# A change to a kernel

A Trainium2 kernel in raw Bass. Each change is traced through the code before it is run; then its result is given, and at the end why.

## The inputs

From the reference program:

~~~python
kernel_name = 'mk_audio_tower_d2_tok_audfeat512_r4_019aff'
~~~

The reference program's inputs, by name, type and shape:

~~~text
x: float32 [32, 500, 64]
L0_tok_weight: float32 [128, 192]
L0_tok_bias: float32 [1, 128]
L0_attn_theta_log: float32 [256]
L0_attn_nu_log: float32 [256]
L0_attn_gamma_log: float32 [256]
L0_attn_B_re: float32 [256, 128]
L0_attn_B_im: float32 [256, 128]
L0_attn_C_re: float32 [128, 256]
L0_attn_C_im: float32 [128, 256]
L0_attn_D: float32 [128, 128]
L0_ffn_gate_weight: float32 [16, 128]
L0_ffn_w1: float32 [16, 512, 128]
L0_ffn_w2: float32 [16, 128, 512]
L1_attn_Wq: float32 [128, 128]
L1_attn_Wk: float32 [128, 128]
L1_attn_Wv: float32 [128, 128]
L1_attn_Wo: float32 [128, 128]
L1_attn_idx_sample: int32 [38]
L1_ffn_w1: float32 [64, 128, 256]
L1_ffn_b1: float32 [64, 256]
L1_ffn_w2: float32 [64, 256, 128]
L1_ffn_b2: float32 [64, 128]
L1_ffn_router_w: float32 [128, 64]
L1_ffn_router_b: float32 [64]
~~~

## The kernel

This version passes the check below. Parts that the changes do not touch are left out, as marked.

~~~python
from contextlib import ExitStack
import concourse.bass as bass
from concourse import mybir
ALU = mybir.AluOpType
ACT = mybir.ActivationFunctionType
X = mybir.AxisListType.X
F32 = mybir.dt.float32
F16 = mybir.dt.float16
BF16 = mybir.dt.bfloat16
I32 = mybir.dt.int32
U32 = mybir.dt.uint32
B, L, D = 32, 166, 128
T = B * L
HALF = L // 2
NT = 2 * B
CH = 2 * L
NC = T // CH
# ... lines 18 to 22 left out
FC = FF0 // 128
E1, FF1, TOP1 = 64, 256, 42
HC = FF1 // 128
NH, DH = 8, 16
# ... lines 27 to 29 left out
GE, NG = 16, 4
TW, CW = 128, 384
NTW, NCW = 42, 14
# ... lines 33 to 36 left out
ST = 384
NST = (2 * T + E0 * (ST - 1)) // ST
SHARE = 1.0 / 64
SENT = -2.0e38
MARK = -3.0e38
CUT = -2.5e38
WARM = 8
EPS = 1e-5
SCL = 256.0
ROUND = 12582912.0
LOG2E = 1.4426950408889634
LN2_HI, LN2_LO = 0.693359375, -2.12194440e-4
INV2PI = 0.15915494309189535
PI2_A, PI2_B = 6.28125, 0.0019350051879882812
PI2_C = 6.283185307179586 - 6.28125 - 0.0019350051879882812
def chunk(c):
    return bass.ts(c, CH)
class Kernel:
# ... lines 55 to 63 stand in the diff
GC = GB * LC
TIMES = LC + STEP - 1
TABLE_ANGLE = 60
class RecurrenceTables:
    def __init__(self, nc, k, ctx):
        def sb(name, shape, dt=F32):
            return ctx.enter_context(nc.sbuf_tensor(f"lru_{name}", shape, dt))
        self.nc, self.k = nc, k
        self.steps = [0]
        self.par = sb("par", [128, 3, 2])
        self.w_b = sb("w_b", [128, 2, HID])
        self.w_cr = sb("w_cr", [128, 2, 2, 128])
        self.w_d = sb("w_d", [128, 128])
        self.ex = sb("ex", [128, 7, 4])
        self.bits = sb("bits", [128, 4], I32)
# ... lines 79 to 111 left out
        g = self.nc.gpsimd
        g.iota(self.time[:, 0:LC], [[STEP, LC]], base=STEP, channel_multiplier=0,
               allow_small_or_imprecise_dtypes=True).then_inc(self.time_made, 1)
        g.iota(self.time[:, LC:], [[1, STEP - 1]], base=1, channel_multiplier=0,
               allow_small_or_imprecise_dtypes=True).then_inc(self.time_made, 1)
    def pool_diagonals(self, pool, ident):
        pool.wait_ge(self.factors_made, 1)
        shape = [128, 2 * STEP, 128]
        for m in range(2):
            factor = self.factor[:, m, :, 0:STEP]
            for p in range(2):
                self.nc.gpsimd.tensor_tensor(self.on_diag[:, m, p], ident.unsqueeze(1).broadcast_to([128, STEP, 128]),
                                             factor[:, p].unsqueeze(2).broadcast_to([128, STEP, 128]), ALU.mult).then_inc(self.diag_made, 1)
    def pe_turn_inputs(self, pe):
# ... lines 126 to 139 stand in the diff
    def act_sines(self, act):
        act.wait_ge(self.step, TABLE_ANGLE)
        self.nc.scalar.activation(self.ang[:, 1], self.ang[:, 0], ACT.Sin).then_inc(self.sine, 1)
        self.nc.scalar.activation(self.ang[:, 2], self.ang[:, 0], ACT.Sin, scale=0.5).then_inc(self.sine, 1)
    def dve_tables(self, dve, made, count):
        par, ex, bits, mag, ph = self.par, self.ex, self.bits, self.mag, self.ph
        time, ang, decay, powers, factor = self.time, self.ang, self.decay, self.powers, self.factor
        n = self.steps
        v = self.nc.vector
        def step(ins):
            n[0] += 1
            ins.then_inc(self.step, 1)
            dve.wait_ge(self.step, n[0])
        def exponential(out, x, cols):
# ... lines 154 to 167 left out
        def wrapped(x, work, turns):
            step(v.tensor_scalar(work, turns, INV2PI, ROUND, ALU.mult, ALU.add))
            step(v.tensor_scalar(work, work, ROUND, None, ALU.subtract))
            for part in (PI2_A, PI2_B, PI2_C):
                step(v.scalar_tensor_tensor(x, work, -part, x, ALU.mult, ALU.add))
# ... lines 173 to 197 left out
        dve.wait_ge(made, count)
# ... lines 199 to 232 left out
class Tokens:
    MADE = 8
    PARTS = ((0, 1), (1, 2), (2, 4), (4, 8), (8, 12), (12, 16))
    def __init__(self, nc, k, ctx, tables):
        self.nc, self.k, self.tables = nc, k, tables
# ... lines 238 to 241 left out
        self.x_in = [k.semaphore(f"tok_x_in{p}") for p in range(len(self.PARTS))]
# ... lines 243 to 245 left out
        self.made = k.semaphore("const_made")
    def sync(self, sp):
        a = self.k.a
        self.tables.sync_parameters(sp)
        sp.dma_start(self.wt[:], a["w_tok"]).then_inc(self.w_in, 16)
        sp.dma_start(self.bs[:], a["bias"]).then_inc(self.w_in, 16)
        for p, (start, end) in enumerate(self.PARTS):
            cols = slice(start * CH, end * CH)
            sp.dma_start(self.xs[:, :, cols], a["x"][:, :, cols]).then_inc(self.x_in[p], 16)
        self.tables.sync_weights(sp)
    def pool(self, pool):
        g, k, blank, made = self.nc.gpsimd, self.k, self.blank, self.made
        self.tables.pool_time()
        g.memset(k.ident[:], 0.0).then_inc(blank, 1)
        g.memset(k.h[:, T:TP], 0.0).then_inc(made, 1)
        g.memset(k.sel[:], 0.0).then_inc(blank, 1)
# ... lines 262 to 269 left out
        g.affine_select(out=k.sel[:], in_=k.sel[:], compare_op=ALU.not_equal, fill=1.0 / SCL, base=0,
# ... lines 271 to 274 left out
        g.affine_select(out=k.sel[:], in_=k.sel[:], compare_op=ALU.not_equal, fill=1.0 / SCL, base=-E1,
# ... lines 276 to 278 left out
        pool.wait_ge(made, self.MADE)
    def pe(self, pe):
        k = self.k
        pe.wait_ge(self.w_in, 32)
        for p, (start, end) in enumerate(self.PARTS):
            pe.wait_ge(self.x_in[p], 16)
            for c in range(start, end):
                if c >= 4:
                    pe.wait_ge(self.h_ready, c - 3)
                for q in range(2):
                    last = self.nc.tensor.matmul(k.bank[:, c % 4, 0:CH], self.wt[:, q, :], self.xs[:, q, c * CH:(c + 1) * CH],
                                                 start=(q == 0), stop=(q == 1))
                last.then_inc(self.prod, 1)
        pe.wait_ge(self.made, self.MADE)
        self.tables.pe_turn_inputs(pe)
        pe.wait_ge(self.h_ready, NC)
    def act(self, act):
        k = self.k
        act.wait_ge(self.w_in, 32)
        for c in range(NC):
# ... lines 299 to 306 stand in the diff
        self.nc, self.k = nc, k
        self.width, self.tile, self.count, self.first = width, tile, count, first
        self.per = width // tile
        self.tiles = count * self.per
        if sq is None:
            sq = ctx.enter_context(nc.sbuf_tensor(f"{name}_sq", [128, DEEP, width], F32))
        self.sq = sq
        if st is None:
            st = ctx.enter_context(nc.sbuf_tensor(f"{name}_st", [tile, 4, self.tiles], F32))
        self.st = st
        self.mean = k.semaphore(f"{name}_mean")
        self.centred = k.semaphore(f"{name}_centred")
        self.squared = k.semaphore(f"{name}_squared")
        self.var = k.semaphore(f"{name}_variance")
        self.root = k.semaphore(f"{name}_root")
# ... lines 322 to 327 left out
    def columns(self, part):
        cut = self.first * self.per
        return slice(cut, self.tiles) if part else slice(0, cut)
    def variances(self, part):
        return self.k.bank[0:self.tile, 6 + part, self.columns(part)]
    def pe_means(self, pe, c, j):
        k = self.k
        pe.wait_ge(self.centred, c + 1)
        self.nc.tensor.matmul(k.bank[:, j, 0:self.width], k.mean_w[:], k.h[:, self.span(c)], start=True,
                              stop=True).then_inc(self.mean, 1)
    def pe_squares(self, pe, c, j, part):
        k, tile = self.k, self.tile
        if not isinstance(c, int) or c + AHEAD < self.count:
            self.pe_means(pe, c + AHEAD, (j + AHEAD) % DEEP)
        pe.wait_ge(self.squared, c + 1)
        for q in range(self.per):
# ... lines 344 to 353 stand in the diff
                self.pe_squares(pe, DEEP * i + j, j, 0)
        for c in range(looped * DEEP, self.count - 1):
            self.pe_squares(pe, c, c % DEEP, self.part_of(c))
        pe.wait_ge(self.centred, self.count + DEEP)
    def pe_last(self, pe):
        self.pe_squares(pe, self.count - 1, (self.count - 1) % DEEP, 1)
    def centre(self, dve, c, j):
        k = self.k
        dve.wait_ge(self.mean, c + 1)
        self.nc.vector.tensor_tensor(k.hc[:, self.span(c)], k.h[:, self.span(c)], k.bank[:, j, 0:self.width],
                                     ALU.subtract).then_inc(self.centred, 1)
    def dve_begin(self, dve, part):
        dve.wait_ge(self.var, (self.count if part else self.first) + DEEP)
        self.nc.vector.tensor_scalar(self.st[:, 0, self.columns(part)], self.variances(part), EPS, None,
                                     ALU.add).then_inc(self.step, 1)
    def dve_end(self, dve, part):
        v, st, step, at, n = self.nc.vector, self.st, self.step, self.columns(part), 5 * part
        dve.wait_ge(self.root, part + 1)
# ... lines 372 to 380 left out
    def dve_most(self, dve, between=None):
# ... lines 382 to 386 left out
        for c in range(looped * DEEP, self.count):
# ... lines 388 to 398 left out
    def act_root(self, act, part):
        act.wait_ge(self.step, 5 * part + 1)
        at = self.columns(part)
        self.nc.scalar.activation(self.st[:, 1, at], self.st[:, 0, at], ACT.Sqrt).then_inc(self.root, 1)
    def act_most(self, act, table):
# ... lines 404 to 408 left out
        for c in range(looped * DEEP, self.count):
# ... lines 410 to 412 left out
def recurrence(nc, k, tables, tokens):
    a = k.a
    with ExitStack() as ctx:
        def sb(name, shape, dt=F32):
            return ctx.enter_context(nc.sbuf_tensor(f"lru_{name}", shape, dt))
        def sem(name):
            return k.semaphore(f"lru_{name}")
        w_out, w_in, lags, decay, b_turned, on_diag = (tables.w_out, tables.w_in, tables.lags, tables.decay, tables.b_turned,
                                                       tables.on_diag)
        NGR = B // GB
        PERG = NC // NGR
# ... lines 424 to 432 left out
        piece = E0 * FF0 // NC
# ... lines 434 to 437 left out
        stats = Statistics(nc, k, ctx, "n1", CH, HALF, NC, NC // 2,
# ... lines 439 to 449 left out
        turned = sem("ends_turned")
# ... lines 451 to 464 left out
        def _(sp):
            tokens.sync(sp)
            sp.wait_ge(zeros_made, 1)
            sp.dma_start(k.slots.rearrange("(p n) d -> p n d", p=128),
                         zeros[:].unsqueeze(1).broadcast_to([128, NST * ST // 128, 2 * 128])).then_inc(k.zeroed, 16)
            for p in range(NC):
# ... lines 471 to 475 left out
        def _(pool):
            g = nc.gpsimd
            def diagonal(c):
                pool.wait_ge(stats.ready, stats.part_of(c) + 1)
                if c >= 2:
                    pool.wait_ge(spread, c - 1)
                g.tensor_tensor(diag[:, c % 2], k.ident[:, 0:HALF].unsqueeze(1).broadcast_to([128, 4, HALF]),
                                k.rstd[:, 4 * c:4 * c + 4].unsqueeze(2).broadcast_to([128, 4, HALF]),
                                ALU.mult).then_inc(diag_ready, 1)
            tokens.pool(pool)
            g.memset(zeros[:], 0.0).then_inc(zeros_made, 1)
            tables.pool_diagonals(pool, k.ident[:])
            for c in range(NC):
                diagonal(c)
        @block.scalar
# ... lines 491 to 497 stand in the diff
                sc.activation(w_in[:, p].rearrange("p q m d -> p q (m d)"), k.bank[:, 2 + 2 * p:4 + 2 * p, :], ACT.Copy).then_inc(in_ready, 1)
            def widen(n):
                j, cols = n % 2, slice(n * piece, (n + 1) * piece)
                act.wait_ge(raw_in[j], 16 * (n // 2 + 1))
                sc.activation(w0_first[:, cols], wst[:, j, :], ACT.Copy).then_inc(w_high, 1)
                if n >= 2:
                    act.wait_ge(k.w0_split, n - 1)
                sc.activation(wide[:, j], wst[:, j, :], ACT.Copy, scale=1.0 / SHARE).then_inc(w_wide, 1)
            act.wait_ge(lag_product, 1)
            sc.activation(lags[:].rearrange("p j d -> p (j d)"), k.bank[:, 6, :], ACT.Copy).then_inc(lag_ready, 1)
            for n in range(NC):
                widen(n)
        @block.vector
        def _(dve):
            v = nc.vector
            cos, sin = tables.ang[:, 2], tables.ang[:, 1]
# ... lines 514 to 529 left out
            def state_part(g, p):
# ... lines 531 to 535 left out
                v.tensor_tensor(by_step(va[:]), pair, tab(cos, p), ALU.mult).then_inc(turned, 1)
                v.tensor_tensor(by_step(vb[:]), pair, tab(sin, p), ALU.mult).then_inc(turned, 1)
                dve.wait_ge(turned, 2 * m + 2)
# ... lines 539 to 569 left out
            tables.dve_tables(dve, tokens.made, tokens.MADE)
            v.memset(ut[:], 0.0).then_inc(blank, 1)
            v.memset(state_of[:, :, :, :, :, 0:1], 0.0).then_inc(blank, 1)
            def between(c):
                if c == stats.first:
                    tables.dve_factors(dve)
# ... lines 576 to 583 left out
            tables.dve_out_tables(dve)
# ... lines 585 to 608 left out
        def _(pe):
# ... lines 610 to 616 left out
            def in_tables(p):
                for q, factors in enumerate((((0, 0), (2, 1)), ((0, 1), (1, 0)))):
                    for n, (part, m) in enumerate(factors):
                        last = t.matmul(k.bank[:, 2 + 2 * p + q, :], b_turned[:, p, part],
                                        on_diag[:, m, p].rearrange("p i d -> p (i d)"), start=(n == 0), stop=(n == 1))
                last.then_inc(in_product, 1)
            def lag_tables():
                products = [(p, part) for p in range(2) for part in range(2)]
                for n, (p, part) in enumerate(products):
                    last = t.matmul(k.bank[:, 6, :], b_turned[:, p, part], w_out[:, 0:STEP, p, part], start=(n == 0), stop=(n == 3))
                    if n == 0:
                        t.matmul(k.bank[:, 6, 0:128], k.ident[:], tables.w_d[:], start=False, stop=False)
                last.then_inc(lag_product, 1)
            def step_ends(g):
                pe.wait_ge(u_ready, PERG * (g + 1))
                for p in range(2):
                    if g:
                        pe.wait_ge(turned, 2 * (2 * (g - 1) + p) + 2)
# ... lines 635 to 639 left out
                                            start=(i == 0), stop=(i == STEP - 1))
                    last.then_inc(ends, 1)
            def output(g, i):
                n = STEP * g + i
                if n >= 2:
                    pe.wait_ge(y_added, n - 1)
                bank = k.bank[:, 6 + i % 2, 0:GC]
                for j in range(i + 1):
                    t.matmul(bank, lags[:, j], ut[:, g % UB, i - j], start=(j == 0), stop=False)
                for p in range(2):
                    if i == 0:
                        pe.wait_ge(state, 2 * (2 * g + p) + 2)
                    for q in range(2):
                        last = t.matmul(bank, w_out[:, i + 1, p, q], state_of[:, g % 2, p, q, :, 0:LC], start=False,
# ... lines 654 to 660 stand in the diff
            pe.wait_ge(tables.done, 4)
            pe.wait_ge(tables.diag_made, 4)
            for p in range(2):
                in_tables(p)
                spread_rstd(2 + p)
            step_ends(0)
            for c in range(PERG, 2 * PERG):
                spread_rstd(c)
            pe.wait_ge(tables.out_made, 8)
            lag_tables()
            step_ends(1)
            pe.wait_ge(lag_ready, 1)
            for g in range(NGR):
                if g + 2 < NGR:
# ... lines 675 to 709 left out
def first_mixture(nc, k):
    a = k.a
    with ExitStack() as ctx:
        def sb(name, shape, dt=F32):
            return ctx.enter_context(nc.sbuf_tensor(f"m0_{name}", shape, dt))
        def sem(name):
            return k.semaphore(f"m0_{name}")
        BIG = float(1 << 20)
        RING, SETS, PARTS = 6, 4, 2
        FP = FC // PARTS
# ... lines 720 to 724 left out
        rows = sb("rows", [128, NTW, E0 + 8])
        left = sb("left", [128, NTW, E0 + 8])
# ... lines 727 to 731 left out
        before = sb("before", [128, 128], F16)
# ... lines 733 to 735 left out
        place = sb("place", [128, E0, NTW])
        absent = sb("absent", [128, E0, NTW])
        edge = sb("edge", [128, E0, NTW])
        few = sb("few", [128, 8, E0])
        spot = sb("spot", [128, 2, NTW])
        slot = sb("slot", [128, 2, NTW], U32)
        line = sb("line", [128, NST])
        tile_no = sb("tile_no", [128, 1])
        past = sb("past", [128, NST, E0 - 1])
        owner = sb("owner", [128, NST])
        owner_i = sb("owner_i", [1, NST], I32)
        owned = sb("owned", [NST, 2, E0])
        part = sb("part", [128, NST, FC])
        part_t = sb("part_t", [NST, FC * 128])
# ... lines 750 to 755 stand in the diff
        gate_in = sem("gate_in")
        cleared = sem("outputs_cleared")
        made = sem("made")
        scaled = sem("rstd_scaled")
        product = sem("token_product")
        first = sem("token_first")
        second = sem("token_second")
        s = sem("routing_step")
        expd = sem("exp_ready")
        counted = sem("counted")
        ranked = sem("ranked")
        slots = sem("slots_ready")
        shared = sem("weights_ready")
        owners = sem("owners_ready")
        turned = sem("weights_turned")
        rt_ready = sem("rt_ready")
        sent = sem("rows_sent")
        x_in = [sem(f"x_in{p}") for p in range(RING)]
# ... lines 774 to 779 stand in the diff
        gathered = sem("expert_gathered")
        y_ready = sem("y_ready")
        y_kept = sem("y_kept")
        out = sem("out_ready")
        added = sem("out_added")
        block = ctx.enter_context(nc.Block())
        w0 = k.weights[:, 0].rearrange("p a b -> p (a b)")
        w0_parts = w0[:, 0:E0 * FF0], w0[:, E0 * FF0:]
        w2 = k.w0_down.rearrange("p (e f d) -> p e f d", e=E0, f=FC)
        def span(c):
            return slice(c * CW, (c + 1) * CW)
        def token_banks(b):
            return k.bank[:, b % 4, 0:3 * (128 + E0)].rearrange("p (n d) -> p n d", n=3)
        def set_banks(j):
            return k.bank[:, FP * (j % SETS):FP * (j % SETS) + FP, 0:ST]
# ... lines 795 to 797 left out
        def _(sp):
# ... lines 799 to 801 left out
            for j in range(NST):
                if j >= RING:
                    sp.wait_ge(up, PARTS * (j - RING + 1))
                sp.dma_start_transpose(xt[:, j % RING], k.slots[j * ST:(j + 1) * ST, :]).then_inc(x_in[j % RING], 16)
            late.sync_kept(sp)
        @block.gpsimd
        def _(pool):
# ... lines 809 to 811 left out
            g.memset(going[:], 1.0).then_inc(made, 1)
            g.memset(hsum[:], 0.0).then_inc(made, 1)
            g.memset(ym[:], 0.0).then_inc(cleared, 1)
            g.iota(line[:], [[1, NST]], base=0, channel_multiplier=0, allow_small_or_imprecise_dtypes=True).then_inc(made, 1)
            g.iota(tile_no[:], [[0, 1]], base=0, channel_multiplier=1, allow_small_or_imprecise_dtypes=True).then_inc(made, 1)
            pool.wait_ge(made, 6)
            g.memset(going[:, :, 0:1], 0.0).then_inc(made, 1)
            g.affine_select(out=before[:], in_=before[:], compare_op=ALU.is_ge, fill=0.0, base=-1,
                            pattern=[[1, 128]], channel_multiplier=-1).then_inc(made, 1)
            pool.wait_ge(k.zeroed, 16)
            pool.wait_ge(second, NCW)
            pool.wait_ge(slots, 1)
            for n in range(NTW):
                rows_n = min(TW, T - n * TW)
# ... lines 826 to 831 stand in the diff
            sc.activation(gi[:, 0:128], k.ident[:], ACT.Copy).then_inc(gate_in, 1)
            stats.act_most(act, 4)
            for b in range(NCW):
                if b == 1:
                    stats.act_root(act, 1)
                if b in (0, stats.first):
                    p = stats.part_of(b)
                    act.wait_ge(stats.ready, p + 1)
                    sc.activation(scale[:, stats.columns(p)], k.rstd[:, stats.columns(p)], ACT.Copy,
                                  scale=1.0 - SHARE).then_inc(scaled, 1)
                    act.wait_ge(scaled, p + 1)
                act.wait_ge(product, b + 1)
                for q in range(3):
                    n = 3 * b + q
                    last = sc.activation(u_tok[:, n, 0], token_banks(b)[:, q, 0:128], ACT.Identity, scale=scale[:, n:n + 1])
                last.then_inc(first, 1)
            act.wait_ge(s, 2)
            sc.activation(gap[:], gap[:], ACT.Exp).then_inc(expd, 1)
            for c in range(NCW):
                for i in (2 * c, 2 * c + 1):
                    late.act_piece(act, i)
# ... lines 853 to 861 stand in the diff
            n = [0]
            def link(ins):
                n[0] += 1
                ins.then_inc(s, 1)
                dve.wait_ge(s, n[0])
            def wide(t):
                return t.unsqueeze(2).broadcast_to([128, NTW, E0])
            v.memset(rows[:, :, E0:], SENT)
            stats.dve_most(dve)
            stats.dve_begin(dve, 1)
            for b in range(NCW):
                if b == 1:
                    stats.dve_end(dve, 1)
                if b in (0, stats.first):
# ... lines 876 to 878 left out
                v.tensor_tensor(rows[:, tiles, 0:E0], token_banks(b)[:, :, 128:], k.rstd[:, tiles].unsqueeze(2).broadcast_to([128, 3, E0]),
# ... lines 880 to 886 left out
            for m in range(NTW):
                last = v.max(top[:, m], rows[:, m])
            link(last)
            v.tensor_tensor(gap[:], rows[:, :, 0:E0], wide(top[:, :, 0]), ALU.subtract).then_inc(s, 1)
            n[0] += 1
            link(v.memset(top[:, :, 2:8], SENT))
            for m in range(NTW):
                last = v.match_replace(left[:, m], top[:, m], rows[:, m], MARK)
            link(last)
            by_tile = mask[:].rearrange("p e n -> p n e")
            link(v.tensor_scalar(by_tile, left[:, :, 0:E0], CUT, None, ALU.is_le))
# ... lines 898 to 909 left out
            count, whole, ends, start = few[:, 0], few[:, 1], few[:, 2], few[:, 3]
            v.tensor_tensor(halves(place[:]), halves(upto[:]), totals, ALU.subtract)
            link(v.tensor_scalar(whole, upto[:, :, NTW - 1], 1.0 / ST, 0.5 - 0.5 / ST, ALU.mult, ALU.add))
# ... lines 913 to 917 left out
            link(v.scalar_tensor_tensor(place[:], start.unsqueeze(2).broadcast_to([128, E0, NTW]), float(ST), place[:], ALU.mult,
# ... lines 919 to 923 left out
            v.tensor_reduce(spot[:, 0], edge[:].rearrange("p e n -> p n e"), X, ALU.min)
            link(v.tensor_reduce(spot[:, 1], place[:].rearrange("p e n -> p n e"), X, ALU.max))
            v.tensor_copy(slot[:], spot[:]).then_inc(slots, 1)
            link(v.tensor_reduce(tot[:, 0], gap[:], X, ALU.add))
            link(v.reciprocal(tot[:, 1], tot[:, 0]))
            v.tensor_tensor(wt[:], gap[:], wide(tot[:, 1]), ALU.mult).then_inc(shared, 1)
            for i in range(late.count // 2):
                late.dve_piece(dve, i)
            link(v.tensor_tensor(past[:], line[:].unsqueeze(2).broadcast_to([128, NST, E0 - 1]),
                                 ends[:, 0:E0 - 1].unsqueeze(1).broadcast_to([128, NST, E0 - 1]), ALU.is_ge))
            link(v.tensor_reduce(owner[:], past[:], X, ALU.add))
            v.tensor_copy(owner_i[:], owner[0:1]).then_inc(owners, 1)
            v.tensor_scalar(count, upto[:, :, NTW - 1], 1.0, None, ALU.max)
            v.tensor_scalar(owned[:, 0], ends[0:NST], tile_no[0:NST, 0:1], None, ALU.is_gt)
            v.tensor_scalar(owned[:, 1], start[0:NST], tile_no[0:NST, 0:1], None, ALU.is_le).then_inc(s, 1)
            n[0] += 1
            dve.wait_ge(s, n[0])
            link(v.tensor_tensor(owned[:, 0], owned[:, 0], owned[:, 1], ALU.mult))
            link(v.reciprocal(few[:, 4], count))
# ... lines 943 to 951 stand in the diff
            v.tensor_copy(hsum[:, :, 0:E0 * E0:E0 + 1], k.bank[:, 1, 0:FC * E0].rearrange("p (f e) -> p f e", f=FC)).then_inc(gathered, 1)
            dve.wait_ge(cleared, 1)
            dve.wait_ge(y_ready, 1)
            v.tensor_copy(ym[0:E0], k.bank[0:E0, 7, 0:128]).then_inc(y_kept, 1)
            for c in range(NCW):
                dve.wait_ge(out, c + 1)
                v.tensor_tensor(k.h[:, span(c)], k.h[:, span(c)], k.bank[:, c % 4, 0:CW], ALU.add).then_inc(added, 1)
        @block.tensor
        def _(pe):
            t = nc.tensor
            stats.pe_most(pe)
            stats.pe_last(pe)
            pe.wait_ge(gate_in, 17)
            for b in range(NCW):
# ... lines 966 to 976 left out
            last.then_inc(ranked, 1)
            pe.wait_ge(shared, 1)
            for c in range(NCW):
                if c >= 4:
                    pe.wait_ge(rt_ready, c - 3)
                for q in range(3):
                    last = t.transpose(k.bank[0:E0, c % 4, q * TW:(q + 1) * TW], wt[:, 3 * c + q], k.ident[:])
                last.then_inc(turned, 1)
            pe.wait_ge(rt_ready, NCW)
            pe.wait_ge(owners, 1)
            pe.wait_ge(k.w0_split, NC)
            for j in range(NST):
                pe.wait_ge(x_in[j % RING], 16 * (j // RING + 1))
                expert = pe.value_load(owner_i[0:1, j:j + 1], min_val=0, max_val=E0 - 1)
# ... lines 991 to 1004 stand in the diff
            pe.wait_ge(parts_kept, 1)
            for f in range(FC):
                last = t.matmul(k.bank[:, 1, f * E0:(f + 1) * E0], part_t[:, f * 128:(f + 1) * 128], owned[:, 0], start=True, stop=True)
            last.then_inc(by_expert, 1)
            pe.wait_ge(gathered, 1)
            for f in range(FC):
                for x in range(E0):
                    last = t.matmul(k.bank[0:E0, 7, 0:128], hsum[:, f, x * E0:(x + 1) * E0], w2[:, x, f, :],
                                    start=(x == 0 and f == 0), stop=(x == E0 - 1 and f == FC - 1))
            last.then_inc(y_ready, 1)
            pe.wait_ge(y_kept, 1)
            for c in range(NCW):
                if c >= 4:
                    pe.wait_ge(added, c - 3)
                t.matmul(k.bank[:, c % 4, 0:CW], ym[:], k.hc[:, span(c)], start=True, stop=True).then_inc(out, 1)
class Choice:
    def __init__(self, nc, k, ctx):
# ... lines 1022 to 1027 left out
        self.count = sb("count", [128, L])
# ... lines 1029 to 1033 left out
        self.turned = k.semaphore("ch_counts_turned")
# ... lines 1035 to 1057 left out
    def dve_number(self, dve, g):
        v = self.nc.vector
        if g:
            dve.wait_ge(self.turned, g)
        self.link(dve, v.tensor_scalar(self.chosen[:], self.cand[:, 0:L], CUT, None, ALU.is_le))
        self.link(dve, v.tensor_tensor_scan(self.count[:], self.k.ones[:, 0:1].broadcast_to([128, L]), self.chosen[:], 0.0,
                                            ALU.mult, ALU.add))
        v.tensor_tensor(self.count[:], self.count[:], self.chosen[:], ALU.mult).then_inc(self.counted, 1)
        dve.wait_ge(self.counted, g + 1)
        v.tensor_copy(self.rank[:, g], self.count[:]).then_inc(self.kept, 1)
    def pe_counts(self, pe, g, cols):
        pe.wait_ge(self.counted, g + 1)
        for half in range(2):
            last = self.nc.tensor.transpose(self.k.bank[0:HALF, 6, cols + half * 128:cols + (half + 1) * 128],
                                            self.count[:, half * HALF:(half + 1) * HALF], self.k.ident[:])
        last.then_inc(self.turned, 1)
    def dve_keep(self, dve, g, cols):
        dve.wait_ge(self.turned, g + 1)
        self.nc.vector.tensor_copy(self.rank_t[:, :, g * 128:(g + 1) * 128],
                                   self.k.bank[0:HALF, 6, cols:cols + 256].rearrange("p (a b) -> p a b", a=2)).then_inc(self.kept, 1)
def sparse_attention(nc, k):
    a = k.a
    with ExitStack() as ctx:
        def sb(name, shape, dt=F32):
            return ctx.enter_context(nc.sbuf_tensor(f"at_{name}", shape, dt))
        def sem(name):
            return k.semaphore(f"at_{name}")
# ... lines 1085 to 1097 left out
        made = sem("made")
        step = sem("choose_step")
        step_pe = sem("choose_product")
        with ExitStack() as first:
# ... lines 1102 to 1104 left out
            stats = Statistics(nc, k, first, "n3", CH, HALF, NC, NC // 2)
# ... lines 1106 to 1130 left out
            def exists(c):
                return not isinstance(c, int) or 0 <= c < NC
            def chunks(eng, work):
                for c in range(2):
                    work(c, c)
                with eng.Fori(1, NC // 2 - 1) as i:
                    for j in range(2):
                        work(2 * i + j, j)
                for c in range(NC - 2, NC):
                    work(c, c % 2)
            SPLIT, CHOICE_COLS = NC // 2, 128
            TAKE, COUNT = SPLIT + 1, NC - 2
# ... lines 1143 to 1145 left out
            def _(sp):
# ... lines 1147 to 1150 left out
                k.expert_weights.sync_pieces(sp, *PIECES_N3)
                k.expert_weights.sync_pieces(sp, *PIECES_SAMPLE)
            @block.gpsimd
            def _(pool):
# ... lines 1155 to 1157 left out
                k.expert_weights.pool_pieces(pool, *PIECES_N3)
                first, end = PIECES_SAMPLE
                for c in range(NC):
# ... lines 1161 to 1181 left out
            def _(act):
# ... lines 1183 to 1204 left out
            def _(dve):
# ... lines 1206 to 1212 left out
                def places(c):
# ... lines 1214 to 1224 left out
                    if c == 13:
                        link(v.tensor_reduce(pos[:, 1, 0:2], pick[:, :, 0:NS], X, ALU.add))
# ... lines 1227 to 1230 left out
                def normed(c, j):
# ... lines 1232 to 1236 left out
                    v.tensor_reduce(u_sum[:, bass.ts(c, 2)], ut[:, j].rearrange("p (b l) -> p b l", b=2), X,
                                    ALU.add).then_inc(u_summed, 1)
                def work(c, j):
# ... lines 1240 to 1249 left out
                    for q in range(4):
# ... lines 1251 to 1253 left out
                        sc = score_bank(j, q).rearrange("p (h s) -> p h s", h=NH)
                        dve.wait_ge(sc_ready, m + 1)
                        v.tensor_reduce(peak[:, q % 2], sc[:, :, 0:NS], X, ALU.max).then_inc(peaked, 1)
                        dve.wait_ge(peaked, m + 1)
                        v.tensor_tensor(m_all[:, q % 2, bass.ds((2 * c + q // 2) * NH, NH)], peak[:, q % 2],
                                        sc[:, :, NS:NS + 1].rearrange("p a b -> p (a b)"), ALU.subtract).then_inc(measured, 1)
# ... lines 1260 to 1272 left out
                for c in range(SPLIT, NC):
                    work(c, c % 2)
            @block.tensor
            def _(pe):
# ... lines 1277 to 1329 left out
                stats.pe_most(pe)
# ... lines 1331 to 1344 left out
                for c in range(SPLIT, NC):
                    work(c, c % 2)
                pe.wait_ge(u_summed, NC)
                pe.wait_ge(q_copied, NC)
# ... lines 1349 to 1352 left out
def attend(nc, k, q_all, kt_all, v_all, v_mean, w_o, hmu, choice, expand, uline, urow, hmt):
    with ExitStack() as ctx:
        def sb(name, shape, dt=F32):
            return ctx.enter_context(nc.sbuf_tensor(f"att_{name}", shape, dt))
        def sem(name):
            return k.semaphore(f"att_{name}")
# ... lines 1359 to 1373 left out
        rows = sem("rank_rows")
# ... lines 1375 to 1383 left out
        turned = sem("prob_turned")
# ... lines 1385 to 1401 left out
        def _(act):
            s = nc.scalar
            def exponentials(b, x):
# ... lines 1405 to 1407 left out
                if exists(b - 2):
                    act.wait_ge(turned, b - 1)
# ... lines 1410 to 1412 left out
            def turned_copy(b, x):
                if not exists(b):
                    return
                act.wait_ge(turned, b + 1)
# ... lines 1417 to 1440 left out
        def _(dve):
# ... lines 1442 to 1445 left out
            v.tensor_reduce(urow[:, 4:5], urow[:, 0:4], X, ALU.add).then_inc(prep, 1)
# ... lines 1447 to 1449 left out
            def one_hots(b, x):
                if not exists(b):
                    return
                dve.wait_ge(rows, b + 1)
# ... lines 1454 to 1471 left out
            def maxima(b, x):
# ... lines 1473 to 1477 left out
                v.tensor_reduce(nmax[:, x % 2], k.bank[0:GR, 2, 0:2 * L].rearrange("p (g l) -> p g l", g=2), X, ALU.max,
# ... lines 1479 to 1523 left out
        def _(pe):
            t = nc.tensor
            def rank_rows(b, gb, at):
# ... lines 1527 to 1531 left out
                last.then_inc(rows, 1)
# ... lines 1533 to 1550 left out
            def turn(b, x):
# ... lines 1552 to 1561 left out
                last.then_inc(turned, 1)
# ... lines 1563 to 1609 left out
            with pe.Fori(1, passes - 1) as i:
                one_pass(i, 0)
            choice.pe_counts(pe, 1, 0)
            pe.wait_ge(choice.kept, 3)
            one_pass(passes - 1, 0, last=True)
            with pe.Fori(passes, 2 * passes - 1) as i:
                one_pass(i, 1)
            one_pass(2 * passes - 1, 1, last=True)
            for b in range(B, B + 3):
                score(b - 1, b - 1)
                project(b - 3, b - 3)
                values(b - 2, b - 2)
                scatter(b - 2, b - 2)
                turn(b - 1, b - 1)
# ... lines 1624 to 1630 stand in the diff
            return ctx.enter_context(nc.sbuf_tensor(f"ew_{name}", shape, dt))
        self.nc, self.k = nc, k
        self.raw = sb("raw", [128, 2, PIECE])
        self.left = sb("left", [128, PIECE])
        self.made = sb("made", [128, 2, 2, PIECE], F16)
        self.raw_in = [k.semaphore(f"ew_raw_in{p}") for p in range(2)]
        self.rounded = k.semaphore("ew_rounded")
        self.raw_read = k.semaphore("ew_raw_read")
        self.widened = k.semaphore("ew_widened")
        self.split = k.semaphore("ew_split")
    def place(self, n):
        mat, cols = n % GROUP // PIECES, slice(n % PIECES * PIECE, (n % PIECES + 1) * PIECE)
        if n < GROUP:
            return self.k.weights[:, 0, 2 * mat:2 * mat + 2, cols]
        return self.made[:, n % 2]
    def sync_load(self, sp, n):
        src = self.k.a["e_w1"] if n % GROUP < PIECES else self.k.a["e_w2"]
        if n >= 2:
            sp.wait_ge(self.raw_read, n - 1)
        first = n // GROUP * GE * HC * 128 + n % PIECES * PIECE
        sp.dma_start(self.raw[:, n % 2, :], src[:, first:first + PIECE]).then_inc(self.raw_in[n % 2], 16)
    def sync_keep(self, sp, n):
        if n < GROUP:
            return
        mat, cols = n % GROUP // PIECES, slice(n % PIECES * PIECE, (n % PIECES + 1) * PIECE)
        sp.wait_ge(self.split, n + 1)
        sp.dma_start(self.k.kept[n // GROUP - 1, :, 2 * mat:2 * mat + 2, cols], self.made[:, n % 2]).then_inc(self.k.kept_out[n % 2], 16)
    def sync_pieces(self, sp, first, end):
# ... lines 1659 to 1663 left out
        if end == 2 * GROUP:
            for p in range(2):
                sp.wait_ge(self.k.kept_out[p], 16 * GROUP // 2)
    def pool_pieces(self, pool, first, end):
        g = self.nc.gpsimd
        for n in range(first, end):
            raw, left, out = self.raw[:, n % 2, :], self.left[:], self.place(n)
            pool.wait_ge(self.raw_in[n % 2], 16 * (n // 2 + 1))
            if n - 2 >= GROUP:
                pool.wait_ge(self.k.kept_out[n % 2], 16 * ((n - GROUP) // 2))
# ... lines 1674 to 1677 left out
            g.tensor_tensor(left, raw, out[:, 0], ALU.subtract).then_inc(self.raw_read, 1)
            pool.wait_ge(self.raw_read, n + 1)
            g.tensor_scalar(left, left, 1.0 / SHARE, 1.0, ALU.mult, ALU.mult).then_inc(self.widened, 1)
            pool.wait_ge(self.widened, n + 1)
            g.tensor_tensor(out[:, 1], left, out[:, 0], ALU.add).then_inc(self.split, 1)
class LateWeights:
    def __init__(self, nc, k, ctx):
# ... lines 1685 to 1689 left out
        self.made = sb("made", [128, 2, 2, PIECE], F16)
# ... lines 1691 to 1695 left out
        self.first, self.end = PIECES_SENDING
        self.count = self.end - self.first
    def sync_pieces(self, sp):
        def load(i):
            if i >= self.count:
                return
            n = self.first + i
            src = self.k.a["e_w1"] if n % GROUP < PIECES else self.k.a["e_w2"]
            if i >= 2:
                sp.wait_ge(self.widened, i - 1)
            first = n // GROUP * GE * HC * 128 + n % PIECES * PIECE
# ... lines 1707 to 1709 left out
        for i in range(self.count):
            n = self.first + i
            mat, cols = n % GROUP // PIECES, slice(n % PIECES * PIECE, (n % PIECES + 1) * PIECE)
            load(i + 2)
            sp.wait_ge(self.split, i + 1)
            sp.dma_start(self.k.kept[n // GROUP - 1, :, 2 * mat:2 * mat + 2, cols], self.made[:, i % 2]).then_inc(self.kept_out[i % 2], 16)
    def sync_kept(self, sp):
        for p in range(2):
            sp.wait_ge(self.kept_out[p], 16 * self.count // 2)
    def act_piece(self, act, i):
        if i >= self.count:
# ... lines 1721 to 1735 left out
def second_mixture(nc, k, out):
    a = k.a
    with ExitStack() as ctx:
        def sb(name, shape, dt=F32):
            return ctx.enter_context(nc.sbuf_tensor(f"m1_{name}", shape, dt))
        def sem(name):
            return k.semaphore(f"m1_{name}")
# ... lines 1743 to 1770 left out
        stats = Statistics(nc, k, ctx, "n4", CW, TW, NCW, 6, squares)
# ... lines 1772 to 1784 left out
        turned = sem("comb_turned")
# ... lines 1786 to 1788 left out
        up = [sem(f"up{c}") for c in range(HC)]
# ... lines 1790 to 1811 left out
        def _(sp):
# ... lines 1813 to 1824 left out
            for grp in range(1, NG):
# ... lines 1826 to 1830 left out
        def _(pool):
# ... lines 1832 to 1852 left out
            with pool.Fori(0, NG * NWB * GE // 2) as i:
# ... lines 1854 to 1862 left out
        def _(act):
            sc = nc.scalar
            stats.act_most(act, 6)
            def u_highs(c):
# ... lines 1867 to 1869 left out
                sc.activation(u_first[:, span(c)], ut[:, c % 2], ACT.Copy, scale=1.0 - SHARE).then_inc(u_high, 1)
            def comb_copies(p):
                act.wait_ge(turned, p + 1)
                sc.activation(two(comb[:, p % 2]), k.bank[0:E1, 2:4, 0:CW], ACT.Copy).then_inc(comb_ready, 1)
            def biases(p):
                act.wait_ge(bias_ready, p + 1)
                sc.activation(two(acc[:, 2 * p * CW:2 * (p + 1) * CW]), k.bank[:, 6:8, 0:CW], ACT.Copy).then_inc(acc_ready, 1)
# ... lines 1877 to 1880 left out
            for p in range(NP):
                j = p % 2
                act.wait_ge(least, p + 1)
                for n in range(PT):
                    last = sc.activation(ex[:, j, n], row[:, j, n, 0:E1], ACT.Exp, scale=-1.0, bias=red[:, j, 0, n:n + 1],
# ... lines 1886 to 1893 left out
                for n in range(PT):
                    last = sc.activation(ex[:, j, n], ex[:, j, n], ACT.Exp, scale=red[:, j, 2, n:n + 1], bias=red[:, j, 3, n:n + 1])
# ... lines 1896 to 1900 left out
            def expert(grp, tb, e, x):
                it = number(grp, tb, e)
                act.wait_ge(up[0], it + 1)
                sc.activation(banks0(x), banks0(x), ACT.Gelu, bias=b1[:, bass.ds(grp * GE + e, 1), 0]).then_inc(gelu[0], 1)
                act.wait_ge(up[1], it + 1)
                act.wait_ge(second_of[1], it + 1)
                sc.activation(two(hidden[:, x % 2]), banks1, ACT.Gelu, bias=b1[:, bass.ds(grp * GE + e, 1), 1]).then_inc(gelu[1], 1)
                act.wait_ge(gelu[0], it + 1)
                act.wait_ge(y_ready[1], it + 1)
                sc.activation(two(h0[:, x, 0]), banks0(x), ACT.Copy, scale=1.0 - SHARE).then_inc(first_of[0], 1)
# ... lines 1911 to 1915 left out
            for grp in range(NG):
# ... lines 1917 to 1921 left out
        def _(dve):
# ... lines 1923 to 1947 left out
            for p in range(NP):
# ... lines 1949 to 1957 left out
                v.tensor_reduce(r[:, 0], row[:, j, :, 0:E1], X, ALU.min).then_inc(least, 1)
# ... lines 1959 to 1972 left out
                link(v.tensor_reduce(r[:, 4], ex[:, j], X, ALU.add))
# ... lines 1974 to 2003 left out
            steps = NG * NWB * GE
            for it in range(steps):
                second(it - 1)
                tb = it // GE - (NG - 1) * NWB
# ... lines 2008 to 2015 left out
        def _(pe):
# ... lines 2017 to 2025 left out
            def turn(p):
# ... lines 2027 to 2031 left out
                last.then_inc(turned, 1)
# ... lines 2033 to 2040 left out
            stats.pe_most(pe)
# ... lines 2042 to 2054 left out
            def up_of(grp, tb, e, c):
# ... lines 2056 to 2066 left out
                last.then_inc(up[c], 1)
# ... lines 2068 to 2082 left out
            def sums(tb):
                for q in range(2):
                    pe.wait_ge(y_added[q], (NG - 1) * NWB * GE + (tb + 1) * GE + 1)
# ... lines 2086 to 2112 left out
            pe.wait_ge(k.expert_weights.split, GROUP)
# ... lines 2114 to 2123 left out
            for grp in range(NG):
                last_group = grp == NG - 1
# ... lines 2126 to 2133 left out
            for e in (GE - 2, GE - 1):
                for q in range(2):
                    down_of(NG - 1, NWB - 1, e, q)
            sums(NWB - 1)
def audio_tower(nc, a, out):
    k = Kernel()
    k.a = a
    with ExitStack() as ctx:
# ... lines 2142 to 2144 left out
        def semaphore(name):
            early.append(nc.alloc_semaphore(name=name))
            return early[-1]
        k.semaphore = lambda name: ctx.enter_context(nc.semaphore(name))
        k.bank = ctx.enter_context(nc.psum_tensor("bank", [128, 8, 512], F32))
# ... lines 2150 to 2155 left out
        k.cells = sb("cells", [1, 8])
        k.hm = sb("hm", [128, NH])
        k.sel = sb("sel", [128, E0 + 1, 128], F16)
# ... lines 2159 to 2162 left out
        k.slots = nc.dram_tensor("expert_slots", (NST * ST, 2 * 128), F16, kind="Internal").ap()
        k.kept = nc.dram_tensor("expert_factors", (NG - 1, 128, 4, GE * HC * 128), F16, kind="Internal").ap()
        k.comb = nc.dram_tensor("expert_shares", (E1, TP), F32, kind="Internal").ap()
        k.kept_out = [k.semaphore(f"expert_factors_out{p}") for p in range(2)]
        with ExitStack() as inner:
            lasting, k.semaphore = k.semaphore, semaphore
            tables = RecurrenceTables(nc, k, inner)
            recurrence(nc, k, tables, Tokens(nc, k, inner, tables))
# ... lines 2171 to 2178 left out
def kernel(**i):
# ... lines 2180 to 2184 left out
    lay = {
# ... lines 2186 to 2198 left out
        "w2": i["L0_ffn_w2"].reshape(E0, D, FC, 128).transpose(3, 0, 2, 1),
# ... lines 2200 to 2217 left out
~~~

## The check

Each version is built for the chip and then run in the instruction-level simulator with its race detector on. The run must end, and the outputs must be finite and agree with the reference within bounds. A version can fail by a data race, a semaphore race, a deadlock, NaN or inf, wrong values, a read of memory that it has not written, or a refusal by the build. The simulator fills memory that was never written with NaN and refuses most reads of bytes that still belong to an earlier tile. The race detector takes semaphore waits and drains, with what follows from them, as order. Queue order serves between TensorE's matmuls and transposes, except in the row-tile case below; on another engine it does not order a compute instruction's write after an earlier compute instruction's read, whatever the distance. It also counts as data races, when nothing orders them, two engines on one PSUM bank and 32-partition quadrant, reads included; two matmuls from different row tiles of one tiling mode into one bank and quadrant; and two Pool instructions in which different Q7 cores both read or both write the same 16 partitions, the cores being counted from each operand's start partition. A wait on an engine's compute instruction covers its earlier compute instructions. Most reads of SBUF or PSUM bytes last written under another tensor's name are refused, padding included.

## Change 1, to the kernel above

~~~diff
--- before.py
+++ after.py
@@ -55,9 +55,9 @@
     pass
 def load_table(nc, k, n, function):
     nc.scalar.activation(k.cells[:, n + 1:n + 2], k.cells[:, 0:1], function)
-def warm_up(nc, k):
-    for _ in range(WARM):
-        nc.tensor.matmul(k.bank[:, 7, :], k.sel[:, 0, :], k.sel[:, 0:4, :].rearrange("p a b -> p (a b)"), start=True, stop=True)
+def warm_up(nc, k, bank, count):
+    for _ in range(count):
+        nc.tensor.matmul(k.bank[:, bank, :], k.sel[:, 0, :], k.sel[:, 0:4, :].rearrange("p a b -> p (a b)"), start=True, stop=True)
 STEP = 4
 LC = -(-L // STEP)
 GB = 8
@@ -126,14 +126,14 @@
         pe.wait_ge(self.weights_in, 80)
         for p in range(2):
             for q in range(2):
-                last = self.nc.tensor.transpose(self.k.bank[:, 7, (2 * p + q) * 128:(2 * p + q + 1) * 128],
+                last = self.nc.tensor.transpose(self.k.bank[:, 5, (2 * p + q) * 128:(2 * p + q + 1) * 128],
                                                 self.w_b[:, q, p * 128:(p + 1) * 128], self.k.ident[:])
         last.then_inc(self.b_product, 1)
     def act_turned_inputs(self, act):
         act.wait_ge(self.gammas, 1)
         act.wait_ge(self.b_product, 1)
         for p in range(2):
-            turned = self.k.bank[:, 7, 2 * p * 128:(2 * p + 2) * 128]
+            turned = self.k.bank[:, 5, 2 * p * 128:(2 * p + 2) * 128]
             self.nc.scalar.activation(self.b_turned[:, p, 0:2].rearrange("p q d -> p (q d)"), turned, ACT.Copy,
                                       scale=self.par[:, 2, p:p + 1]).then_inc(self.done, 1)
             self.nc.scalar.activation(self.b_turned[:, p, 2], turned[:, 128:], ACT.Copy, scale=self.gamma[:, p:p + 1]).then_inc(self.done, 1)
@@ -299,8 +299,8 @@
             act.wait_ge(self.prod, c + 1)
             self.nc.scalar.activation(k.h[:, c * CH:(c + 1) * CH], k.bank[:, c % 4, 0:CH], ACT.Identity,
                                       bias=self.bs[:]).then_inc(self.h_ready, 1)
-        self.tables.act_sines(act)
-        self.tables.act_turned_inputs(act)
+            if c == NC - 5:
+                self.tables.act_sines(act)
 DEEP, AHEAD = 4, 3
 class Statistics:
     def __init__(self, nc, k, ctx, name, width, tile, count, first, sq=None, st=None):
@@ -344,10 +344,12 @@
             last = self.nc.tensor.matmul(k.bank[0:tile, 6 + part, bass.ds(c * self.per + q, 1)],
                                          self.sq[:, j, q * tile:(q + 1) * tile], k.mean_w[:, 0:1], start=True, stop=True)
         last.then_inc(self.var, 1)
-    def pe_most(self, pe):
+    def pe_most(self, pe, unread=0):
         pe.sem_inc(self.var, DEEP)
         for c in range(AHEAD):
             self.pe_means(pe, c, c)
+        if unread:
+            warm_up(self.nc, self.k, 4, unread)
         looped = self.first // DEEP
         with pe.Fori(0, looped) as i:
             for j in range(DEEP):
@@ -491,7 +493,9 @@
         def _(act):
             sc = nc.scalar
             tokens.act(act)
+            act.wait_ge(tokens.made, tokens.MADE)
             stats.act_most(act, 3)
+            tables.act_turned_inputs(act)
             stats.act_root(act, 1)
             for p in range(2):
                 act.wait_ge(in_product, p + 1)
@@ -654,7 +658,7 @@
                                         stop=(p == 1 and q == 1))
                 last.then_inc(y_ready, 1)
             tokens.pe(pe)
-            stats.pe_most(pe)
+            stats.pe_most(pe, 2 * WARM)
             for c in range(2):
                 spread_rstd(c)
             stats.pe_last(pe)
@@ -750,6 +754,7 @@
         hsum = sb("hsum", [128, FC, E0 * E0])
         ym = sb("ym", [128, 128])
         xt = sb("xt", [128, RING, 2, ST], F16)
+        later_half = [t[:].rearrange("p n e -> p (n e)")[:, 0:FP * ST].rearrange("p (f n) -> p f n", f=FP) for t in (rows, left)]
         squares = xt[:].rearrange("p a b c -> p (a b c)").bitcast(F32)[:, 0:DEEP * CW].rearrange("p (n c) -> p n c", n=DEEP)
         stats = Statistics(nc, k, ctx, "n2", CW, TW, NCW, 6, squares)
         rt = k.hc[0:E0, :]
@@ -774,6 +779,9 @@
         up = sem("up_ready")
         silu = sem("silu_ready")
         summed = sem("silu_summed")
+        later_silu = sem("later_silu_ready")
+        folded = sem("half_folded")
+        fold_summed = sem("fold_summed")
         parts_turned = sem("tile_sums_turned")
         parts_kept = sem("tile_sums_kept")
         by_expert = sem("expert_sums")
@@ -826,6 +834,10 @@
                 for m in range(2):
                     g.indirect_dma_start(out=k.slots, out_offset=bass.IndirectOffsetOnAxis(ap=slot[0:rows_n, m, n:n + 1], axis=0),
                                          in_=u_tok[0:rows_n, n].rearrange("p a b -> p (a b)"), in_offset=None).then_inc(sent, 16)
+            for j in range(NST):
+                pool.wait_ge(later_silu, j + 1)
+                fold = later_half[j % 2]
+                g.tensor_tensor(fold[:, :, 0:ST // 2], fold[:, :, 0:ST // 2], fold[:, :, ST // 2:], ALU.add).then_inc(folded, 1)
         @block.scalar
         def _(act):
             sc = nc.scalar
@@ -853,9 +865,13 @@
                 act.wait_ge(turned, c + 1)
                 sc.activation(rt[:, span(c)], k.bank[0:E0, c % 4, 0:CW], ACT.Copy).then_inc(rt_ready, 1)
             load_table(nc, k, 1, ACT.Silu)
-            for j in range(PARTS * NST):
-                act.wait_ge(up, j + 1)
-                sc.activation(set_banks(j), set_banks(j), ACT.Silu).then_inc(silu, 1)
+            for j in range(NST):
+                act.wait_ge(up, PARTS * j + 1)
+                sc.activation(set_banks(2 * j), set_banks(2 * j), ACT.Silu).then_inc(silu, 1)
+                act.wait_ge(up, PARTS * j + 2)
+                if j >= 2:
+                    act.wait_ge(fold_summed, j - 1)
+                sc.activation(later_half[j % 2], set_banks(2 * j + 1), ACT.Silu).then_inc(later_silu, 1)
         @block.vector
         def _(dve):
             v = nc.vector
@@ -943,9 +959,15 @@
             link(v.tensor_tensor(owned[:, 0], owned[:, 0], few[0:NST, 4], ALU.mult))
             for i in range(late.count // 2, late.count):
                 late.dve_piece(dve, i)
-            for j in range(PARTS * NST):
+            def fold_sum(j):
+                dve.wait_ge(folded, j + 1)
+                v.tensor_reduce(part[:, j, FP:FC], later_half[j % 2][:, :, 0:ST // 2], X, ALU.add).then_inc(fold_summed, 1)
+            for j in range(NST):
                 dve.wait_ge(silu, j + 1)
-                v.tensor_reduce(part[:, j // PARTS, j % PARTS * FP:(j % PARTS + 1) * FP], set_banks(j), X, ALU.add).then_inc(summed, 1)
+                v.tensor_reduce(part[:, j, 0:FP], set_banks(2 * j), X, ALU.add).then_inc(summed, 1)
+                if j:
+                    fold_sum(j - 1)
+            fold_sum(NST - 1)
             dve.wait_ge(parts_turned, 1)
             v.tensor_copy(part_t[:], k.bank[0:NST, 0, :]).then_inc(parts_kept, 1)
             dve.wait_ge(by_expert, 1)
@@ -991,14 +1013,15 @@
                 for f in range(FC):
                     n = PARTS * j + f // FP
                     if f % FP == 0 and n >= SETS:
-                        pe.wait_ge(summed, n - SETS + 1)
+                        pe.wait_ge(later_silu if n % PARTS else summed, (n - SETS) // PARTS + 1)
                     for m in range(2):
                         last = t.matmul(set_banks(n)[:, f % FP], w0_parts[m][:, bass.ds(expert * FF0 + f * 128, 128)],
                                         xt[:, j % RING, m], start=(m == 0), stop=(m == 1))
                     if f % FP == FP - 1:
                         last.then_inc(up, 1)
             pe.wait_ge(k.w2_in, 16)
-            pe.wait_ge(summed, PARTS * NST)
+            pe.wait_ge(summed, NST)
+            pe.wait_ge(fold_summed, NST)
             for f in range(FC):
                 last = t.transpose(k.bank[0:NST, 0, f * 128:(f + 1) * 128], part[:, :, f], k.ident[:])
             last.then_inc(parts_turned, 1)
@@ -1624,7 +1647,7 @@
 PIECES = 4
 PIECE = GE * HC * 128 // PIECES
 GROUP = 2 * PIECES
-PIECES_N3, PIECES_SAMPLE, PIECES_SENDING = (0, 3), (3, 2 * GROUP), (2 * GROUP, NG * GROUP)
+PIECES_N3, PIECES_SAMPLE, PIECES_SENDING = (0, 2), (2, 2 * GROUP), (2 * GROUP, NG * GROUP)
 class ExpertWeights:
     def __init__(self, nc, k, ctx):
         def sb(name, shape, dt=F32):
~~~

### Trace

1. Hunks in order.
   - `warm_up` gains a bank and a count.
   - The input transposes and their ACT reads move from bank 7 to bank 5.
   - `act_sines` moves into the token loop at `c == NC - 5`, and `act_turned_inputs` leaves `Tokens.act`.
   - `pe_most` gains `unread`, with warm matmuls into bank 4.
   - The recurrence ACT block waits on `tokens.made`, runs `stats.act_most`, then the turned inputs.
   - `pe_most(pe, 2 * WARM)` runs for n1.
   - `later_half` views `rows` and `left`. New semaphores are `later_silu`, `folded`, `fold_summed`.
   - Pool folds halves. ACT splits the Silu work. DVE sums the even set from PSUM and the fold from SBUF. PE waits change.
   - `PIECES_N3` becomes (0, 2) and `PIECES_SAMPLE` (2, 16).

2. `warm_up` signature. Is there another caller with two arguments? None is printed besides `pe_most`; left-out lines cannot be checked. Operands: `k.sel` is `[128, E0 + 1, 128]` F16, so `[:, 0:4]` is 512 columns, one fp32 bank. PE passed `pe.wait_ge(self.made, self.MADE)` in `Tokens.pe` first. The printed `sel` memset increments `blank`, and some lines that carry its selects' increments are left out; Pool's own last wait is the same count of 8.

3. Bank 4 from 16 warm matmuls. Tokens use `c % 4`, statistics use banks 0..3, 6 and 7. The next printed writer is `in_tables(1)`, banks `2 + 2 * 1 + q` = 4 and 5, also on PE with `start=(n == 0)`. MATMULs complete in program order as the Trainium skill's TensorE page states, so nothing of the warm-up survives. No engine reads bank 4 before that.

4. Bank 5 and the delayed ACT read. Why leave bank 7? `variances(1)` is bank `6 + 1` = 7, written while `act_most` runs; an unread transpose there would be lost. Bank 5 is next written by `in_tables(1)`, behind `pe.wait_ge(tables.done, 4)`. ACT gives exactly two increments per p, 4 in all, so all four reads of bank 5 end first. The bank of `spread_rstd(0)` and `(1)`, issued before that wait, is in left-out lines; it also has to live beside `in_tables` in banks 2..5, which runs interleaved with it.

5. Does postponing the turned inputs make a cycle? ACT runs `act_most`, then waits `gammas` 1 and `b_product` 1. `b_product` is raised by PE before `pe_most`. `gammas` used to be awaited before `act_most`, so it cannot depend on squares. PE needs `done` only after `pe_last`; `pe_last` needs squares, all given inside `act_most`. `act_root(1)` follows the turned inputs and needs variances from `pe_last`. No loop in the printed waits. A hidden DVE wait on `done` cannot be excluded, but `b_turned` is read in print only by PE.

6. The added `act.wait_ge(tokens.made, tokens.MADE)`. Formerly ACT inherited `made` through `b_product`, since PE had waited for 8. `act_most` comes first now, so the direct wait restores the order for constants such as `k.cells`. Pool produces `made` without needing ACT.

7. `act_sines` at c = 11 (T = 5312, CH = 332, NC = 16). ACT has raised `h_ready` to 12. It waits `step` 60 from `dve_tables`, the same threshold. Does DVE need tokens 12..15 before step 60? `dve_tables` precedes the chunk work and takes parameters plus Pool's `made`; lines inside it are partly left out. PE at c = 15 waits `h_ready` 12, which is met. The Sin outputs stay behind the same `step` wait.

8. `later_half` shape. FC: `part_t` `[NST, FC * 128]` takes a 512-wide bank, so FC = 4, FF0 = 512, FP = 2. `w0` spans 4 × 4096 = 16384 = 2 × E0 × 512, giving E0 = 16. `rows` holds 42 × 24 = 1008 floats; FP × ST = 768 fits. The view becomes [128, 2, 384], same as `set_banks`. NST = (10624 + 16 × 383) // 384 = 43.

9. Old contents of `rows` and `left`. Last printed reads: `v.max`, the gap subtract, `match_replace`, then the `is_le` on `left`, all on DVE before `owners`. ACT's first write waits `up` 2, PE raises `up` after `pe.wait_ge(owners, 1)`, and a wait covers DVE's earlier instructions. Ordered. The names are unchanged, so no foreign-tensor read arises, and ACT writes all 768 before Pool reads them.

10. ACT counts. j = 0: `up` 1 for set 0, `up` 2 for set 1. j = 20: `up` 41, 42. j = 42: `up` 85, 86 = 2 × 43. PE increments once per n. Correct.

11. PE reuse. n = 4 (set 0, banks 0-1): `summed` ≥ 1, DVE's read of n = 0. n = 5 (banks 2-3): `later_silu` ≥ 1, ACT's read of n = 1. n = 6: `summed` ≥ 2, n = 2. n = 7: `later_silu` ≥ 2, n = 3. n = 85: (81)//2 + 1 = 41, where n = 81 = 2 × 40 + 1, the 41st. DVE never touches odd sets now, and its read of an even set follows ACT's in-place write through `silu`. No bank is shared at once.

12. The fold ring. Pool's j waits `later_silu` j + 1, reads and writes `fold`, raises `folded`. DVE waits `folded` j + 1 and raises `fold_summed`. ACT at j = 2 waits `fold_summed` 1: DVE's read of slot 0, itself after Pool's access. At j = 42 it waits 41, for j = 40. Both WAR and WAW are closed across engines. In the Pool add all operands start at partition 0, so each core keeps to its own partitions; successive adds on one slot are linked by the ring. Operands are SBUF fp32, legal for Pool; PSUM is not touched.

13. Deadlock there? ACT at j wants `fold_sum(j - 2)`, which DVE does after even sum j - 1; that needs `silu` j, given at ACT's j - 1. Pool reaches its loop once its scatters issue, which SP and PE need anyway. The last `fold_sum(42)` follows the loop. No cycle.

14. Tail. PE waits `summed` 43 and `fold_summed` 43, then transposes `part` into bank 0. n = 84 used banks 0-1, read under `summed` 43. n = 85, banks 2-3, was read before `later_silu` 43. Columns 0:2 and 2:4 of each `part` row are written. Bank 7, used at n = 83, is free too.

15. Pieces. N3 does 0, 1; sample does 2..15, ending at `2 * GROUP` = 16, so the `kept_out` branch holds: 8 kept pieces, 4 per parity, 16 × 4 = 64 = `16 * GROUP // 2`. Parity n % 2 is by absolute n. The sample loop's distribution over 16 chunks is left out; 14 pieces against 13 must fit it. `split` totals are unchanged.

16. Values and space: the fp32 sum only changes its grouping. No SBUF is added. Three semaphores are added; the total cannot be formed.

17. Weighing. No fault follows from the printed lines. The riskiest new access is ACT's overwrite of `later_half[j % 2]`, closed by `act.wait_ge(fold_summed, j - 1)`; next is the late read of bank 5, closed by `pe.wait_ge(tables.done, 4)`. The residue is unseen: the `spread_rstd` bank, the sample loop and the semaphore total. The forecast is a pass.

Verdict before the run: it passes the check (chance of passing: 84 in 100).

### Result

The version passed the check.

## Why change 1 passed

A near version failed with a data race:

~~~text
RaceCondition: Single-core race (core 0)
READ(cells) without proper synchronization with prior op WRITE(cells) which is Pool instruction #15, but this READ is only synchronized with Pool instructions through #7.
Prior Instruction I-112 :  PL Memset out=[dt.float32@cells_set:[[8, 1], [1, 8]]] mode=Const constant=0  update:S[const_made]++1
Current Instruction I-217 : ACT Activation out=[dt.float32@cells_set+4:[[8, 1], [1, 1]]] in=[dt.float32@cells_set:[[8, 1], [1, 1]], 0, 1, 0] func=ActivationFunctionType.Sqrt 
~~~

From that version to this one:

~~~diff
--- before.py
+++ after.py
@@ -494,4 +494,5 @@
             sc = nc.scalar
             tokens.act(act)
+            act.wait_ge(tokens.made, tokens.MADE)
             stats.act_most(act, 3)
             tables.act_turned_inputs(act)
~~~

The easiest place to break is the first read of `k.cells` by ACT. `load_table` reads `k.cells[:, 0:1]`, and Pool fills `cells` with a memset that raises `const_made`.

In the passing kernel `tokens.act(act)` ended with `self.tables.act_turned_inputs(act)`. Its `act.wait_ge(self.b_product, 1)` brought the order indirectly: PE raises `b_product` only after `pe.wait_ge(self.made, self.MADE)`. The change moves that call behind `stats.act_most(act, 3)`, so the Sqrt table load no longer has the wait in front of it.

The near version lacks only `act.wait_ge(tokens.made, tokens.MADE)`. Its message names the pair: Pool memset I-112, Pool instruction #15, against ACT activation I-217 with `Sqrt`. The read was synchronized only with Pool instructions through #7. Its output `cells_set+4` fits `n + 1` for table 3. The new line makes ACT wait directly for all eight `made` increments, that memset's included.

The deciding rule is that a read on one engine of bytes written by another needs a semaphore order. It comes from the message; the Trainium skill's architecture overview agrees that engines run in parallel and meet only through semaphores.

The second real risk is the fold ring. `act.wait_ge(fold_summed, j - 1)` protects each slot before ACT overwrites it.

The trace in hindsight. The forecast was right. Step 6 decided it: it names the order once inherited through `b_product`, `k.cells` as one of the constants that need it, and the direct wait that restores it; it does not name the table load that reads `k.cells`. The closing step ranked `later_half` and bank 5 as riskiest and passed over the pair that the near version broke on.

The recount gives NST = 43, `up` reaching 86, 41 for n = 85, and 8 kept pieces, 4 per parity.

Steps 2, 4, 7, 15 and 16 leaned on left-out lines: the select increments, the `spread_rstd` bank, the inside of `dve_tables`, the sample loop and the semaphore total. The pass settles these for the check; none was run on a chip.

To carry over. When a call containing a semaphore wait is moved later on an engine, list every following read that relied on that wait indirectly, small constants read by table loads included, and find a wait that still covers each one.
